# A change to a kernel

A Trainium2 kernel in Tile for eight cores. Each change is traced through the code before it is run; then its result is given, and at the end why.

## The inputs

From the reference program:

~~~python
kernel_name = 'mk_sandwich_d1_jaxref_r4_050e3d'
_drawn_inputs = setup_float32
def setup_float32(seed: int=0):
    np.random.seed(seed)
    _w = jnp.asarray
    def _L0_attn_setup():
        import jax, jax.numpy as jnp
        import numpy as np
        H = 1024
        D = H // 4
        key = jax.random.key(0)
        k1, k2, k3, k4, k5 = jax.random.split(key, 5)
        x = jax.random.normal(k1, (4, 1024, H), dtype=jnp.float32)
        s_in = 1.0 / np.sqrt(H)
        Wqkv = jax.random.normal(k2, (H, 3 * D), dtype=jnp.float32) * s_in
        bqkv = jax.random.normal(k3, (3 * D,), dtype=jnp.float32) * 0.01
        Wo = jax.random.normal(k4, (D, H), dtype=jnp.float32) * (1.0 / np.sqrt(D))
        bo = jax.random.normal(k5, (H,), dtype=jnp.float32) * 0.01
        return {'x': x, 'Wqkv': Wqkv, 'bqkv': bqkv, 'Wo': Wo, 'bo': bo}
    _L0_attn_in = _L0_attn_setup()
    def _L0_ffn_setup():
        import jax, jax.numpy as jnp
        import numpy as np
        D = 1024
        F = 2752
        B, S = (4, 512)
        key = jax.random.key(0)
        k_x, k_g, k_u, k_d = jax.random.split(key, 4)
        scale = 0.02
        return {'x': jax.random.normal(k_x, (B, S, D), dtype=jnp.float32), 'W_gate': jax.random.normal(k_g, (F, D), dtype=jnp.float32) * scale, 'W_up': jax.random.normal(k_u, (F, D), dtype=jnp.float32) * scale, 'W_down': jax.random.normal(k_d, (D, F), dtype=jnp.float32) * scale}
    _L0_ffn_in = _L0_ffn_setup()
    _d = {'L0_attn_x': _L0_attn_in['x'], 'L0_attn_Wqkv': _L0_attn_in['Wqkv'], 'L0_attn_bqkv': _L0_attn_in['bqkv'], 'L0_attn_Wo': _L0_attn_in['Wo'], 'L0_attn_bo': _L0_attn_in['bo'], 'L0_ffn_W_gate': _L0_ffn_in['W_gate'], 'L0_ffn_W_up': _L0_ffn_in['W_up'], 'L0_ffn_W_down': _L0_ffn_in['W_down']}
    _x0 = _d['L0_attn_x']
    _d['L0_attn_x'] = jax.random.normal(jax.random.fold_in(jax.random.key(0), 1), (1, 2048, 1024), dtype=_x0.dtype)
    del _x0
    return _d
def setup_float32(seed=0):
    import zlib
    import numpy as np
    out = dict(_drawn_inputs(seed))
    spreads = {}
    factors = {}
    for name, (base, spread) in spreads.items():
        noise = np.random.default_rng([zlib.crc32(name.encode()), seed]).standard_normal(out[name].shape)
        drawn = base * np.exp(spread * noise) if base else spread * noise
        out[name] = jnp.asarray(drawn.astype(out[name].dtype))
    for name, factor in factors.items():
        out[name] = (out[name] * factor).astype(out[name].dtype)
    return out
def setup_inputs():
    return {k: jnp.asarray(v).astype(jnp.bfloat16) for k, v in setup_float32(0).items()}
~~~

## The kernel

This version passes the check below.

~~~python
import contextlib
from concourse import mybir
from concourse.libnrt import get_dma_mask_from_physical, logical_to_physical_core_id
from concourse.libnrt import PhysicalAddress
from concourse.masks import make_identity
BF = mybir.dt.bfloat16
F32 = mybir.dt.float32
ACT = mybir.ActivationFunctionType
ALU = mybir.AluOpType
AX = mybir.AxisListType
CORES = ("core_a", "core_b", "hbm")
GROUP = [list(range(8))]
P = 128
NT = 22
CH = [0, 8, 14, 22]
D1 = 11
EPS = 1e-5
OUT_ENGINES = 8
def input_shard_spec():
    return {
        "L0_attn_x": (None, CORES, None),
        "L0_ffn_W_gate": (None, CORES),
        "L0_ffn_W_up": (None, CORES),
        "L0_ffn_W_down": (CORES, None),
    }
def route_to_first(arm):
    first = arm.logical - arm.logical % 8
    dst = logical_to_physical_core_id(first, arm.node_id_4 & 1, trn_type="TRN2")
    mask = get_dma_mask_from_physical(arm.pa.phys, dst)
    taken = [e for e in range(16) if mask >> e & 1][-OUT_ENGINES:]
    assert len(taken) == OUT_ENGINES
    pa = PhysicalAddress.from_phys(dst, node_id=arm.node_id_4)
    return pa, sum(1 << e for e in taken)
def kernel(tc, ins, outs):
    nc = tc.nc
    out = outs[0]
    x_in = ins["L0_attn_x"]
    wqkv_in, bqkv_in = ins["L0_attn_Wqkv"], ins["L0_attn_bqkv"]
    wo_in, bo_in = ins["L0_attn_Wo"], ins["L0_attn_bo"]
    wg_in, wu_in, wd_in = ins["L0_ffn_W_gate"], ins["L0_ffn_W_up"], ins["L0_ffn_W_down"]
    ET = mybir.EngineType
    def after(inst, earlier, why):
        tc.add_manual_dep(inst.ins, earlier.ins.name,
                          mybir.DependencyInfo(mybir.DependencyClass.Sync, mybir.DependencyReason.DATA), reason=why)
    es = contextlib.ExitStack()
    with es:
        keep = es.enter_context(tc.sbuf_pool(name="keep", bufs=1))
        natp = es.enter_context(tc.sbuf_pool(name="natp", bufs=1))
        ps_s = es.enter_context(tc.psum_pool(name="ps_s", bufs=4))
        ps_t = es.enter_context(tc.psum_pool(name="ps_t", bufs=2))
        ps_a = es.enter_context(tc.psum_pool(name="ps_a", bufs=2))
        ev_g = keep.tile([P, 8, 2752], BF, name="ev_g")
        ev_u = keep.tile([P, 8, 2752], BF, name="ev_u")
        ev_d = keep.tile([P, 8, NT, P], BF, name="ev_d")
        ev_k = keep.tile([P, 8, 2, 256], BF, name="ev_k")
        ev_v = keep.tile([P, 8, 2, 256], BF, name="ev_v")
        wt1 = keep.tile([P, 2, D1 * P], BF, name="wt1")
        wt2 = keep.tile([P, 2, D1 * P], BF, name="wt2")
        nat2 = keep.tile([P, NT * P], BF, name="nat2")
        xb = keep.tile([P, 2, 1024], BF, name="xb")
        qt = keep.tile([P, 2, 256], BF, name="qt")
        vst = keep.tile([P, 2, 256], BF, name="vst")
        bo2 = keep.tile([2, 1024], BF, name="bo2")
        bv = keep.tile([P, 256], BF, name="bv")
        bqk_b = keep.tile([P, 4], BF, name="bqk_b")
        bqk = keep.tile([P, 4], F32, name="bqk")
        ident = keep.tile([P, P], BF, name="ident")
        mhalf = keep.tile([P, 1], F32, name="mhalf")
        stats = keep.tile([P, 2, 12], F32, name="stats")
        mv = keep.tile([P, 2, 3, 2], F32, name="mv")
        rs = keep.tile([P, 2, 3, 1], F32, name="rs")
        mx = keep.tile([P, 2, 7], F32, name="mx")
        sm = keep.tile([P, 2, 8], F32, name="sm")
        hl = keep.tile([P, 2, 2], BF, name="hl")
        cv = keep.tile([P, 2, 4], F32, name="cv")
        wo = natp.tile([P, 2, 1024], BF, tag="wo", name="wo")
        nat0 = natp.tile([P, NT * P], BF, tag="n0", name="nat0")
        nat1 = natp.tile([P, NT * P], BF, tag="n1", name="nat1")
        xn = wt2[:, :, 0:1024]
        es.enter_context(tc.manual_schedule(engines={ET.PE, ET.Activation, ET.DVE, ET.Pool, ET.SP}))
        def flat(ap):
            return ap.rearrange("p a b -> p (a b)")
        def load_nat(dst, src, c, at=0):
            j0, j1 = CH[c], min(CH[c + 1], 21)
            done = nc.sync.dma_start(out=dst[:, (j0 - at) * P:(j1 - at) * P].rearrange("p (j d) -> p j d", j=j1 - j0),
                                     in_=src[0:2688, :].rearrange("(p j) d -> p j d", j=21)[:, j0:j1, :])
            if c == 2:
                nc.sync.dma_start(out=dst[0:64, (21 - at) * P:(22 - at) * P], in_=src[2688:2752, :])
            return done
        def ln_half(t, h, src, eps=None):
            nc.vector.bn_stats(stats[:, t, 6 * h:6 * h + 6], src)
            if h == 1 and eps is None:
                nc.vector.tensor_scalar_add(stats[:, t, 2:3], stats[:, t, 2:3], 1024.0 * EPS)
            elif h == 1:
                nc.vector.tensor_tensor(out=stats[:, t, 2:3], in0=stats[:, t, 2:3], in1=eps, op=ALU.add)
        def inv_sqrt(dst, src):
            nc.gpsimd.tensor_tensor(out=dst, in0=src, in1=mhalf[:], op=ALU.pow)
        def ln_finish(t, i):
            nc.vector.bn_aggr(mv[:, t, i, :], stats[:, t, :])
            inv_sqrt(rs[:, t, i, :], mv[:, t, i, 1:2])
        def transpose8(dst, src_blocks, copies, pool=ps_t, tag="pt"):
            n = len(src_blocks) // len(copies)
            pt = pool.tile([P, 8, P], BF, tag=tag, name="pt")
            for j, s in enumerate(src_blocks):
                nc.tensor.transpose(pt[:, j, :], s, ident[:])
            for i, copy in enumerate(copies):
                copy(dst[:, i * n:(i + 1) * n, :], pt[:, i * n:(i + 1) * n, :])
        coll = tc.collective(
            replica_groups=GROUP, shared_outs=[ev_k[:], ev_v[:], ev_g[:], ev_u[:], ev_d[:]], sems=12)
        def bcast(i, dst, src):
            inc = cc.remote_dma_broadcast_einops(dst, src, remote_sem=cc.sems[i], repeat="R p f -> S p R f")
            cc.wait_inc(cc.sems[i], inc, acquire=[dst])
        with tc.sbuf_pool(name="early", bufs=1) as ep:
            wqkv = ep.tile([P, 8, 768], BF, name="wqkv")
            xnT = ep.tile([P, 8, 256], BF, name="xnT")
            kst = ep.tile([P, 2, 256], BF, name="kst")
            wq_src = wqkv_in.rearrange("(k p) f -> p k f", p=P)
            def load_w(c):
                nc.sync.dma_start(out=wqkv[:, :, c * 256:(c + 1) * 256], in_=wq_src[:, :, c * 256:(c + 1) * 256])
            for t in range(2):
                for eng, hs in ((nc.sync, slice(0, 512)), (nc.scalar, slice(512, 1024))):
                    eng.dma_start(out=xb[:, t, hs], in_=x_in[0, t * P:(t + 1) * P, hs])
            load_nat(nat0, wg_in, 0)
            load_nat(nat1, wu_in, 0)
            load_w(1)
            load_w(0)
            load_w(2)
            load_nat(nat0, wg_in, 1)
            wo_load = nc.sync.dma_start(out=wo[:], in_=wo_in.rearrange("(k p) c -> p k c", p=P))
            load_nat(nat1, wu_in, 1)
            nc.scalar.dma_start(out=bqk_b[:], in_=bqkv_in[0:512].rearrange("(k p) -> p k", p=P))
            nc.scalar.dma_start(out=bv[:], in_=bqkv_in[512:768].unsqueeze(0).broadcast_to([P, 256]))
            nc.scalar.dma_start(out=bo2[:], in_=bo_in[:].unsqueeze(0).broadcast_to([2, 1024]))
            nc.vector.memset(kst[:], 0.0)
            warm = ps_s.tile([P, 512], F32, tag="s", name="warm")
            def warm_up(n):
                for i in range(n):
                    nc.tensor.matmul(warm[:], lhsT=kst[:, 0, 0:P], rhs=flat(kst[:]), start=True, stop=True)
            warm_up(9)
            make_identity(nc, ident[:])
            nc.gpsimd.memset(mhalf[:], -0.5)
            cc = coll.__enter__()
            def gu_part(slot, natt, c, copy, pool=ps_t, tag="pt", at=0):
                lo, hi = CH[c], CH[c + 1]
                for j0 in range(lo, hi, 8):
                    j1 = min(j0 + 8, hi)
                    pt = pool.tile([P, 8, P], BF, tag=tag, name="pt")
                    for j in range(j0, j1):
                        if j < 21:
                            nc.tensor.transpose(pt[:, j - j0, :], natt[:, (j - at) * P:(j - at + 1) * P], ident[:])
                        else:
                            nc.tensor.transpose(pt[:, j - j0, 0:64], natt[0:64, (j - at) * P:(j - at + 1) * P],
                                                ident[0:64, 0:64])
                    n = min(j1 * P, 2752) - j0 * P
                    done = copy(slot[:, (j0 - lo) * P:(j0 - lo) * P + n], flat(pt[:])[:, 0:n])
                return done
            def gu_send(slot, sem, ev, c):
                lo, hi = CH[c], CH[c + 1]
                w = min(hi * P, 2752) - lo * P
                bcast(sem, ev[:, :, lo * P:lo * P + w], slot[:, 0:w])
            gu_part(wt1[:, 0, :], nat0, 0, nc.scalar.copy, ps_a, "acc")
            gu_part(wt1[:, 1, :], nat1, 0, nc.scalar.copy, ps_a, "acc")
            ln_half(0, 0, xb[:, 0, 0:512])
            ln_half(0, 1, xb[:, 0, 512:1024])
            ln_half(1, 0, xb[:, 1, 0:512])
            ln_finish(0, 0)
            ln_half(1, 1, xb[:, 1, 512:1024])
            ln_finish(1, 0)
            nc.gpsimd.tensor_copy(bqk[:], bqk_b[:])
            for t in range(2):
                nc.vector.tensor_scalar(out=xn[:, t, :], in0=xb[:, t, :], scalar1=mv[:, t, 0, 0:1],
                                        scalar2=rs[:, t, 0, :], op0=ALU.subtract, op1=ALU.mult)
            for t in range(2):
                transpose8(xnT[:, :, t * P:(t + 1) * P], [xn[:, t, k * P:(k + 1) * P] for k in range(8)],
                           [nc.vector.tensor_copy])
            for t in range(2):
                kps = ps_s.tile([P, 2, P], F32, tag="s", name="kps")
                for dh in range(2):
                    for k in range(8):
                        nc.tensor.matmul(kps[:, dh, :], lhsT=wqkv[:, k, 256 + dh * P:256 + (dh + 1) * P],
                                         rhs=xnT[:, k, t * P:(t + 1) * P], start=(k == 0), stop=(k == 7))
                for dh in range(2):
                    kdone = nc.scalar.activation(kst[:, t, dh * P:(dh + 1) * P], kps[:, dh, :], ACT.Identity,
                                                 bias=bqk[:, 2 + dh:3 + dh])
                bcast(t, ev_k[:, :, t, :], kst[:, t, :])
            after(wo_load, kdone, "K first")
            for dh in range(2):
                qps = ps_s.tile([P, 256], F32, tag="s", name="qps")
                for k in range(8):
                    nc.tensor.matmul(qps[:], lhsT=wqkv[:, k, dh * P:(dh + 1) * P],
                                     rhs=xnT[:, k, :], start=(k == 0), stop=(k == 7))
                nc.scalar.activation(qt[:, dh, :], qps[:], ACT.Identity, bias=bqk[:, dh:dh + 1])
            def value_rows(t):
                vps = ps_a.tile([P, 256], F32, tag="acc", name="vps")
                for k in range(8):
                    nc.tensor.matmul(vps[:], lhsT=xnT[:, k, t * P:(t + 1) * P],
                                     rhs=wqkv[:, k, 512:768], start=(k == 0), stop=(k == 7))
                nc.vector.tensor_tensor(out=vst[:, t, :], in0=vps[:], in1=bv[:], op=ALU.add)
                bcast(2 + t, ev_v[:, :, t, :], vst[:, t, :])
            value_rows(0)
            def one_bank():
                return ps_s.tile([P, 512], F32, tag="s", name="s")
            def scores(t, i):
                s = one_bank()
                for dh in range(2):
                    nc.tensor.matmul(s[:], lhsT=qt[:, dh, t * P:(t + 1) * P],
                                     rhs=ev_k[:, 2 * i:2 * i + 2, :, dh * P:(dh + 1) * P],
                                     start=(dh == 0), stop=(dh == 1))
                return s
            def row_max(t, i, s):
                nc.vector.reduce_max(mx[:, t, i:i + 1], s[:], axis=AX.X)
                if i == 1:
                    nc.vector.tensor_scalar(out=mx[:, t, 4:5], in0=mx[:, t, 0:1], scalar1=mx[:, t, 1:2],
                                            scalar2=-1.0 / 16.0, op0=ALU.max, op1=ALU.mult)
                elif i > 1:
                    nc.vector.scalar_tensor_tensor(out=mx[:, t, 8 - i:9 - i], in0=mx[:, t, i:i + 1], scalar=-1.0 / 16.0,
                                                   in1=mx[:, t, 4:5] if i == 2 else mx[:, t, 6:7],
                                                   op0=ALU.mult, op1=ALU.min)
            sA, prA, sB, prB = [], [], [], []
            for i in range(4):
                sA.append(scores(0, i))
                row_max(0, i, sA[i])
            value_rows(1)
            gu_send(wt1[:, 0, :], 4, ev_g, 0)
            gu_send(wt1[:, 1, :], 5, ev_u, 0)
        lp = es.enter_context(tc.sbuf_pool(name="late", bufs=1, reuse_waits="tile"))
        prT = lp.tile([P, 16, P], BF, tag="prT", name="prT")
        oT = lp.tile([P, 2, P], BF, name="oT")
        denT = lp.tile([2, P], BF, name="denT")
        att = [None, None]
        x2 = [None, None]
        def exps(t, c, s):
            pr = lp.tile([P, 1024], BF, tag="pr", bufs=2, name="pr")
            for b in range(2):
                i = 2 * c + b
                nc.scalar.activation(pr[:, b * 512:(b + 1) * 512], s[i][:], ACT.Exp, bias=mx[:, t, 4 + c:5 + c],
                                     scale=1.0 / 16.0, accum_out=sm[:, t, i:i + 1])
            return pr
        def rescale(t, pr):
            nc.vector.tensor_scalar_mul(pr[:], pr[:], sm[:, t, 4:5])
        def factor(t):
            nc.scalar.activation(sm[:, t, 4:5], mx[:, t, 4:5], ACT.Exp, bias=mx[:, t, 5:6], scale=-1.0)
        def filler(n, pool=ps_t, tag="pt"):
            pt = pool.tile([P, 512], F32, tag=tag, name="filler")
            for i in range(n):
                nc.tensor.matmul(pt[:], lhsT=qt[:, 0, 0:P], rhs=flat(qt[:]), start=True, stop=True)
        def prob_T(g, pr, copies, pool=ps_t, tag="pt"):
            transpose8(prT[:, 8 * g:8 * g + 8, :], [pr[:, j * P:(j + 1) * P] for j in range(8)], copies, pool, tag)
        def denominators(t):
            den, part = sm[:, t, 5:6], sm[:, t, 7:8]
            nc.vector.tensor_tensor(out=part, in0=sm[:, t, 2:3], in1=sm[:, t, 3:4], op=ALU.add)
            nc.vector.tensor_tensor(out=den, in0=sm[:, t, 0:1], in1=sm[:, t, 1:2], op=ALU.add)
            yield
            nc.vector.scalar_tensor_tensor(out=den, in0=den, scalar=sm[:, t, 4:5], in1=part,
                                           op0=ALU.mult, op1=ALU.add)
            yield
            nc.vector.tensor_copy(hl[:, t, 0:1], den)
            nc.vector.scalar_tensor_tensor(out=sm[:, t, 6:7], in0=den, scalar=1024.0 * EPS, in1=den,
                                           op0=ALU.mult, op1=ALU.mult)
            yield
            nc.vector.tensor_tensor(out=hl[:, t, 1:2], in0=den, in1=hl[:, t, 0:1], op=ALU.subtract)
            nc.vector.tensor_scalar_mul(part, sm[:, t, 6:7], -1.0 / 1024.0)
            yield
        def den_row(t, copy, pool=ps_t, tag="pt"):
            dps = pool.tile([P, P], F32, tag=tag, name="dps")
            nc.tensor.matmul(dps[0:2, :], lhsT=hl[:, t, :], rhs=ident[:], start=True, stop=True)
            copy(denT[:], dps[0:2, :])
        def values(ops, copies, first=0, between=None):
            for dh in range(2):
                for i in range(16):
                    kb = (first + i) % 16
                    if between is not None and dh == 1 and i == 12:
                        between()
                    nc.tensor.matmul(ops[dh], lhsT=ev_v[:, kb // 2, kb % 2, dh * P:(dh + 1) * P],
                                     rhs=prT[:, kb, :], start=(i == 0), stop=(i == 15))
            for dh in range(2):
                copies[dh](oT[:, dh, :], ops[dh])
        def project(z):
            for h in range(2):
                hs = slice(h * 512, (h + 1) * 512)
                nc.tensor.matmul(z[h], lhsT=denT[:], rhs=bo2[:, hs], start=True, stop=False)
                for dh in range(2):
                    nc.tensor.matmul(z[h], lhsT=oT[:, dh, :], rhs=wo[:, dh, hs], start=False, stop=(dh == 1))
            return z
        def norm_steps(t, z):
            x2[t] = lp.tile([P, 1024], F32, name=f"x2_{t}")
            r1, mean1 = rs[:, t, 1, :], mv[:, t, 1, 0:1]
            for h in range(2):
                ln_half(t, h, z[h], eps=sm[:, t, 6:7])
                yield "moments"
            ln_finish(t, 1)
            yield "normed"
            for h in range(2):
                hs = slice(h * 512, (h + 1) * 512)
                nc.vector.scalar_tensor_tensor(out=x2[t][:, hs], in0=z[h], scalar=mean1, in1=xb[:, t, hs],
                                               op0=ALU.subtract, op1=ALU.mult, accum_out=cv[:, t, h:h + 1])
                yield "products"
            nc.vector.tensor_scalar(out=cv[:, t, 2:3], in0=cv[:, t, 0:1], scalar1=cv[:, t, 1:2],
                                    scalar2=2.0 / 1024.0, op0=ALU.add, op1=ALU.mult)
            nc.vector.tensor_scalar_add(cv[:, t, 3:4], mv[:, t, 0, 1:2], 1.0)
            yield "cov"
            nc.vector.scalar_tensor_tensor(out=cv[:, t, 2:3], in0=r1, scalar=sm[:, t, 7:8], in1=cv[:, t, 2:3],
                                           op0=ALU.mult, op1=ALU.add)
            nc.vector.scalar_tensor_tensor(out=mv[:, t, 2, 0:1], in0=mean1, scalar=r1, in1=mv[:, t, 0, 0:1],
                                           op0=ALU.mult, op1=ALU.add)
            yield "small"
            nc.vector.scalar_tensor_tensor(out=mv[:, t, 2, 1:2], in0=cv[:, t, 2:3], scalar=r1, in1=cv[:, t, 3:4],
                                           op0=ALU.mult, op1=ALU.add)
            inv_sqrt(rs[:, t, 2, :], mv[:, t, 2, 1:2])
            for h in range(2):
                hs = slice(h * 512, (h + 1) * 512)
                nc.vector.scalar_tensor_tensor(out=x2[t][:, hs], in0=z[h], scalar=r1,
                                               in1=xb[:, t, hs], op0=ALU.mult, op1=ALU.add)
                yield "residual"
            xn2 = lp.tile([P, 1024], BF, tag="pr", bufs=2, name="xn2")
            nc.vector.tensor_scalar(out=xn2[:], in0=x2[t][:], scalar1=mv[:, t, 2, 0:1],
                                    scalar2=rs[:, t, 2, :], op0=ALU.subtract, op1=ALU.mult)
            yield "applied"
            if t == 0:
                att[0] = lp.tile([P, 8, P], BF, name="xn2T0")
            else:
                att[1] = n1b[:, CH[2] * P:CH[2] * P + 1024].rearrange("p (k r) -> p k r", k=8)
            transpose8(att[t][:, :, :], [xn2[:, k * P:(k + 1) * P] for k in range(8)],
                       [nc.vector.tensor_copy, nc.scalar.copy])
            nc.vector.tensor_scalar(out=mx[:, t, 0:1], in0=mv[:, t, 1, 0:1], scalar1=rs[:, t, 1, :],
                                    scalar2=-1.0, op0=ALU.mult, op1=ALU.mult)
            yield "transposed"
            nc.scalar.activation(x2[t][:], x2[t][:], ACT.Identity, bias=mx[:, t, 0:1])
            yield "shifted"
        prA.append(exps(0, 0, sA))
        factor(0)
        prA.append(exps(0, 1, sA))
        filler(3)
        for i in range(2):
            sB.append(scores(1, i))
        rescale(0, prA[0])
        for g in range(2):
            prob_T(g, prA[g], [nc.vector.tensor_copy])
        for i in range(2, 4):
            sB.append(scores(1, i))
        den0, den1 = denominators(0), denominators(1)
        next(den0)
        row_max(1, 0, sB[0])
        next(den0)
        row_max(1, 1, sB[1])
        next(den0)
        next(den0)
        values([ps_a.tile([P, P], F32, tag="acc", name="ops")[:] for _ in range(2)],
               [nc.scalar.copy, nc.vector.tensor_copy], between=lambda: den_row(0, nc.vector.tensor_copy))
        prB.append(exps(1, 0, sB))
        row_max(1, 2, sB[2])
        zA = project([ps_t.tile([P, 512], F32, tag="pt", name="z")[:] for _ in range(2)])
        chain0, chain1 = norm_steps(0, zA), None
        row_max(1, 3, sB[3])
        factor(1)
        prB.append(exps(1, 1, sB))
        def run(chain, to):
            while next(chain, to) != to:
                pass
        run(chain0, "normed")
        def evac_later(*args):
            pending.append(args)
        pending = []
        gu_part(wt2[:, 0, :], nat0, 1, evac_later, ps_s, "s")
        prob_T(1, prB[1], [nc.scalar.copy], ps_a, "acc")
        rescale(1, prB[0])
        prob_T(0, prB[0], [nc.scalar.copy], ps_a, "acc")
        nc.scalar.copy(*pending.pop())
        gu_send(wt2[:, 0, :], 6, ev_g, 1)
        next(den1)
        run(chain0, "products")
        next(den1)
        run(chain0, "products")
        next(den1)
        run(chain0, "cov")
        next(den1)
        run(chain0, "residual")
        gu_part(wt2[:, 1, :], nat1, 1, evac_later, ps_a, "acc")
        opsB = [one_bank()[:, 0:P] for _ in range(2)]
        values(opsB, [nc.scalar.copy, nc.scalar.copy], first=8)
        nc.scalar.copy(*pending.pop())
        den_row(1, nc.scalar.copy, ps_a, "acc")
        run(chain0, "transposed")
        zB = project([one_bank()[:] for _ in range(2)])
        chain1 = norm_steps(1, zB)
        last = natp.tile([P, 2, 1024], BF, tag="wo", name="last")
        natc = [last[:, i, :] for i in range(2)]
        load_nat(natc[0], wg_in, 2, at=CH[2])
        load_nat(natc[1], wu_in, 2, at=CH[2])
        nc.sync.dma_start(out=nat2[:, 0:2752], in_=wd_in[:, :])
        gu_send(wt2[:, 1, :], 7, ev_u, 1)
        ht = natp.tile([P, NT * P], BF, tag="n0", name="ht")
        n1b = natp.tile([P, NT * P], BF, tag="n1", name="n1b")
        def hid(t, j):
            return n1b[:, j * P:(j + 1) * P] if t == 1 and j < CH[2] else ht[:, j * P:(j + 1) * P]
        def gate_up(t, jp):
            gu = ps_a.tile([P, 4, P], F32, tag="acc", name="gu")
            for q, ev in ((0, ev_g), (2, ev_u)):
                for jj in range(2):
                    j = jp + jj
                    f0 = min(j * P, 2752 - P)
                    for k in range(8):
                        nc.tensor.matmul(gu[:, q + jj, :], lhsT=ev[:, k, f0:f0 + P],
                                         rhs=att[t][:, k, :], start=(k == 0), stop=(k == 7))
            th = lp.tile([P, 2, P], F32, tag="th", bufs=2, name="th")
            src = n1b if t == 1 and jp < CH[2] else ht
            dst = src[:, jp * P:(jp + 2) * P].rearrange("p (a b) -> p a b", b=P)
            nc.scalar.activation(th[:], gu[:, 0:2, :], ACT.Tanh, scale=0.5)
            nc.vector.scalar_tensor_tensor(out=th[:], in0=th[:], scalar=1.0, in1=gu[:, 0:2, :],
                                           op0=ALU.add, op1=ALU.mult)
            nc.vector.tensor_tensor(out=dst, in0=th[:], in1=gu[:, 2:4, :], op=ALU.mult)
        def d_part(c):
            lo, hi = (0, D1) if c == 0 else (D1, NT)
            if c == 1:
                nc.vector.memset(wt2[0:64, c, 10 * P:11 * P], 0.0)
            for j0 in range(lo, hi, 8):
                j1 = min(j0 + 8, hi)
                pt = ps_t.tile([P, 8, P], BF, tag="pt", name="pt")
                for j in range(j0, j1):
                    if j < 21:
                        src = nat2[:, 0:2688].rearrange("d (p j) -> d j p", j=21)[:, j, :]
                        nc.tensor.transpose(pt[:, j - j0, :], src, ident[:])
                    else:
                        nc.tensor.transpose(pt[:, j - j0, :], nat2[:, 2624:2752], ident[:])
                full = min(j1, 21) - j0
                nc.scalar.mul(wt2[:, c, (j0 - lo) * P:(j0 - lo + full) * P], flat(pt[:, 0:full, :]), 0.5)
                if j1 == NT:
                    nc.scalar.mul(wt2[64:P, c, 10 * P:11 * P], pt[64:P, full, :], 0.5)
            bcast(10 + c, ev_d[:, :, lo:hi, :].rearrange("p r t d -> p r (t d)"), wt2[:, c, :])
        def down(t):
            y = []
            for h in range(2):
                y.append(ps_s.tile([P, 512], F32, tag="s", name="y"))
                for j in range(NT):
                    nc.tensor.matmul(y[h][:], lhsT=hid(t, j),
                                     rhs=ev_d[:, 4 * h:4 * h + 4, j, :], start=(j == 0), stop=(j == NT - 1))
                ln_half(t, h, y[h][:])
            return y
        def finish_steps(t, y):
            ln_finish(t, 0)
            zy = lp.tile([P, 1024], F32, tag="prT", name="zy")
            nc.vector.tensor_scalar_mul(mx[:, t, 1:2], mv[:, t, 0, 0:1], -1.0)
            quarters = [slice(q * 256, (q + 1) * 256) for q in range(4)]
            for qs in quarters[:2]:
                nc.vector.tensor_scalar(out=zy[:, qs], in0=y[0][:, qs], scalar1=mv[:, t, 0, 0:1], scalar2=None,
                                        op0=ALU.subtract)
            nc.scalar.activation(zy[:, 512:1024], y[1][:], ACT.Identity, bias=mx[:, t, 1:2])
            yield
            yo = lp.tile([P, 1024], BF, tag="pr", bufs=2, name="yo")
            orow = out[0].rearrange("(r t p) d -> t p r d", r=8, t=2)[t]
            for qs in quarters:
                nc.vector.scalar_tensor_tensor(out=yo[:, qs], in0=zy[:, qs], scalar=rs[:, t, 0, :],
                                               in1=x2[t][:, qs], op0=ALU.mult, op1=ALU.add)
            lands = [ev_k[:, :, 0, :], ev_k[:, :, 1, :], ev_v[:, :, 0, :], ev_v[:, :, 1, :]]
            parts = [(0, 0, 64), (0, 64, P), (1, 0, P), (2, 0, P), (3, 0, P)]
            with tc.collective(replica_groups=GROUP, shared_outs=[ev_k[:], ev_v[:]], sems=len(parts),
                               alternate_barrier_sems=True) as co:
                for arm in tc.SwitchCoreId([ET.Pool], n=256):
                    pa, mask = route_to_first(arm)
                    rank = arm.logical % 8
                    for i, (q, p0, p1) in enumerate(parts):
                        co.remote_dma(lands[q][p0:p1, rank], yo[p0:p1, quarters[q]], remote_sem=co.sems[i],
                                      pid=pa.pnc, routing_id=pa.rid, dma_engine_mask=mask)
                    if rank == 0:
                        for i, (q, p0, p1) in enumerate(parts):
                            co.wait_inc(co.sems[i], 8 * OUT_ENGINES, acquire=[lands[q][p0:p1]])
            for q, p0, p1 in parts:
                nc.sync.dma_start(out=orow[p0:p1, :, quarters[q]], in_=lands[q][p0:p1])
            yield
        def gate_up_chunk(t, c, between=()):
            between = list(between)
            for jp in range(CH[c], CH[c + 1], 2):
                gate_up(t, jp)
                if between:
                    between.pop(0)()
            for rest in between:
                rest()
        def steps(chain, n):
            def go():
                for _ in range(n):
                    next(chain, None)
            return go
        def both(a, b):
            def go():
                a()
                b()
            return go
        def third_g():
            gu_part(wt1[:, 0, :], natc[0], 2, nc.scalar.copy, at=CH[2])
            gu_send(wt1[:, 0, :], 8, ev_g, 2)
        def third_u():
            gu_part(wt1[:, 1, :], natc[1], 2, nc.scalar.copy, at=CH[2])
            gu_send(wt1[:, 1, :], 9, ev_u, 2)
        gate_up_chunk(0, 0, [steps(chain1, 2)] * 4)
        gate_up_chunk(0, 1, [steps(chain1, 2), third_g, both(steps(chain1, 1), third_u)])
        gate_up_chunk(1, 0, [both(steps(chain0, 9), steps(chain1, 9)), lambda: d_part(0), lambda: d_part(1)])
        gate_up_chunk(1, 1)
        coll.__exit__(None, None, None)
        gate_up_chunk(0, 2)
        fin0 = finish_steps(0, down(0))
        next(fin0)
        gate_up_chunk(1, 2, [steps(fin0, 1), steps(fin0, 9)])
        for _ in finish_steps(1, down(1)):
            pass
~~~

## The check

Each version is built for the chip and then run in the instruction-level simulator with its race detector on. The run must end, and the outputs must be finite and agree with the reference within bounds. A version can fail by a data race, a semaphore race, a deadlock, NaN or inf, wrong values, a read of memory that it has not written, or a refusal by the build. The simulator fills memory that was never written with NaN and refuses most reads of bytes that still belong to an earlier tile. Tile gives a tile its slot at its first write; tiles of one tag take their slots in the order in which the code first writes them, while other ready work may be reordered; a deadlock over slots is found when the kernel is built.

## Change 1, to the kernel above

~~~diff
--- before.py
+++ after.py
@@ -15,6 +15,7 @@
 CH = [0, 8, 14, 22]
 D1 = 11
 EPS = 1e-5
+STEPS = [(0, 64, 2), (64, 32, 1), (96, 32, 1)]
 OUT_ENGINES = 8
 def input_shard_spec():
     return {
@@ -59,9 +60,9 @@
         nat2 = keep.tile([P, NT * P], BF, name="nat2")
         xb = keep.tile([P, 2, 1024], BF, name="xb")
         qt = keep.tile([P, 2, 256], BF, name="qt")
-        vst = keep.tile([P, 2, 256], BF, name="vst")
+        vst = keep.tile([P, 2, 256], BF, tag="vst", name="vst")
         bo2 = keep.tile([2, 1024], BF, name="bo2")
-        bv = keep.tile([P, 256], BF, name="bv")
+        bv = keep.tile([P, 256], BF, tag="bv", name="bv")
         bqk_b = keep.tile([P, 4], BF, name="bqk_b")
         bqk = keep.tile([P, 4], F32, name="bqk")
         ident = keep.tile([P, P], BF, name="ident")
@@ -389,6 +390,15 @@
         load_nat(natc[1], wu_in, 2, at=CH[2])
         nc.sync.dma_start(out=nat2[:, 0:2752], in_=wd_in[:, :])
         gu_send(wt2[:, 1, :], 7, ev_u, 1)
+        folds = {64: keep.tile([P, P], F32, tag="bv", name="fold"), 32: None}
+        tail = keep.tile([P, P + 32], F32, tag="vst", name="tail")
+        folds[32] = tail[:, 0:P]
+        for rows, fold in folds.items():
+            same = fold[:].rearrange("p (b c) -> p b c", c=rows)
+            for g in range(P // rows):
+                ps = slice(g * rows, (g + 1) * rows)
+                nc.gpsimd.tensor_scalar_mul(same[ps], ident[ps, ps].unsqueeze(1).broadcast_to([rows, P // rows, rows]),
+                                            1.0 / 1024.0)
         ht = natp.tile([P, NT * P], BF, tag="n0", name="ht")
         n1b = natp.tile([P, NT * P], BF, tag="n1", name="n1b")
         def hid(t, j):
@@ -436,37 +446,100 @@
                                      rhs=ev_d[:, 4 * h:4 * h + 4, j, :], start=(j == 0), stop=(j == NT - 1))
                 ln_half(t, h, y[h][:])
             return y
-        def finish_steps(t, y):
-            ln_finish(t, 0)
-            zy = lp.tile([P, 1024], F32, tag="prT", name="zy")
-            nc.vector.tensor_scalar_mul(mx[:, t, 1:2], mv[:, t, 0, 0:1], -1.0)
-            quarters = [slice(q * 256, (q + 1) * 256) for q in range(4)]
-            for qs in quarters[:2]:
-                nc.vector.tensor_scalar(out=zy[:, qs], in0=y[0][:, qs], scalar1=mv[:, t, 0, 0:1], scalar2=None,
-                                        op0=ALU.subtract)
-            nc.scalar.activation(zy[:, 512:1024], y[1][:], ACT.Identity, bias=mx[:, t, 1:2])
+        lands = [ev_k[:, :, 0, :], ev_k[:, :, 1, :], ev_v[:, :, 0, :], ev_v[:, :, 1, :]]
+        lands_b = [flat(wt1[:])[:, 0:2048], flat(wt2[:])[:, 0:2048], nat2[:, 0:2048], flat(xb[:])]
+        lands_b = [land.rearrange("p (r c) -> p r c", r=8) for land in lands_b]
+        zy = lp.tile([P, 4, 256], F32, tag="prT", name="zy")
+        def to_first(co, sem, land, src):
+            for arm in tc.SwitchCoreId([ET.Pool], n=256):
+                pa, mask = route_to_first(arm)
+                rank = arm.logical % 8
+                co.remote_dma(land[:, rank], src, remote_sem=sem, pid=pa.pnc, routing_id=pa.rid, dma_engine_mask=mask)
+                if rank == 0:
+                    co.wait_inc(sem, 8 * OUT_ENGINES, acquire=[land])
+        out_coll = tc.collective(replica_groups=GROUP, shared_outs=[ev_k[:], ev_v[:], wt1[:], wt2[:], nat2[:], xb[:]],
+                                 sems=8, alternate_barrier_sems=True)
+        def finish_steps(y):
+            ln_finish(0, 0)
+            nc.vector.tensor_scalar_mul(mx[:, 0, 1:2], mv[:, 0, 0, 0:1], -1.0)
+            yield
+            for q in range(4):
+                nc.scalar.activation(zy[:, q, :], y[q // 2][:, (q % 2) * 256:(q % 2 + 1) * 256], ACT.Identity,
+                                     bias=mx[:, 0, 1:2])
             yield
             yo = lp.tile([P, 1024], BF, tag="pr", bufs=2, name="yo")
-            orow = out[0].rearrange("(r t p) d -> t p r d", r=8, t=2)[t]
-            for qs in quarters:
-                nc.vector.scalar_tensor_tensor(out=yo[:, qs], in0=zy[:, qs], scalar=rs[:, t, 0, :],
-                                               in1=x2[t][:, qs], op0=ALU.mult, op1=ALU.add)
-            lands = [ev_k[:, :, 0, :], ev_k[:, :, 1, :], ev_v[:, :, 0, :], ev_v[:, :, 1, :]]
-            parts = [(0, 0, 64), (0, 64, P), (1, 0, P), (2, 0, P), (3, 0, P)]
-            with tc.collective(replica_groups=GROUP, shared_outs=[ev_k[:], ev_v[:]], sems=len(parts),
-                               alternate_barrier_sems=True) as co:
-                for arm in tc.SwitchCoreId([ET.Pool], n=256):
-                    pa, mask = route_to_first(arm)
-                    rank = arm.logical % 8
-                    for i, (q, p0, p1) in enumerate(parts):
-                        co.remote_dma(lands[q][p0:p1, rank], yo[p0:p1, quarters[q]], remote_sem=co.sems[i],
-                                      pid=pa.pnc, routing_id=pa.rid, dma_engine_mask=mask)
-                    if rank == 0:
-                        for i, (q, p0, p1) in enumerate(parts):
-                            co.wait_inc(co.sems[i], 8 * OUT_ENGINES, acquire=[lands[q][p0:p1]])
-            for q, p0, p1 in parts:
-                nc.sync.dma_start(out=orow[p0:p1, :, quarters[q]], in_=lands[q][p0:p1])
-            yield
+            orow = out[0].rearrange("(r t p) d -> t p r d", r=8, t=2)[0]
+            for q in range(4):
+                qs = slice(q * 256, (q + 1) * 256)
+                nc.vector.scalar_tensor_tensor(out=yo[:, qs], in0=zy[:, q, :], scalar=rs[:, 0, 0, :],
+                                               in1=x2[0][:, qs], op0=ALU.mult, op1=ALU.add)
+                if q % 2:
+                    yield
+            for q in range(4):
+                to_first(co, co.sems[q], lands[q], yo[:, q * 256:(q + 1) * 256])
+            for q in range(4):
+                nc.sync.dma_start(out=orow[:, :, q * 256:(q + 1) * 256], in_=lands[q])
+            yield
+        def residual_in_steps():
+            x2s = natp.tile([P, 1024], F32, tag="wo", name="x2s")
+            for i, (r0, n, _) in enumerate(STEPS):
+                w, at = n * 8, r0 * 8
+                for g in range(P // n):
+                    nc.sync.dma_start(out=x2s[g * n:(g + 1) * n, at:at + w], in_=x2[1][r0:r0 + n, g * w:(g + 1) * w])
+            return x2s
+        def down_in_steps(x2s):
+            yo = lp.tile([P, 1024], BF, tag="pr", bufs=2, name="yo")
+            orow = out[0].rearrange("(k t r) c -> t r k c", k=8, t=2)[1]
+            sent = iter(range(4))
+            def multiply(step, y, j0, j1):
+                r0, n, _ = STEPS[step]
+                w = n * 8
+                for j in range(j0, j1):
+                    for g in range(P // n):
+                        lo = g * w // P
+                        nc.tensor.matmul(y[g * n:(g + 1) * n, 0:w], lhsT=hid(1, j)[:, r0:r0 + n],
+                                         rhs=ev_d[:, lo:lo + w // P, j, :], start=(j == 0), stop=(j == NT - 1),
+                                         tile_position=(0, g * n))
+            def moments(step, y):
+                at, w = STEPS[step][0] * 8, STEPS[step][1] * 8
+                m = tail[:, P + 8 * step:P + 8 * step + 8]
+                nc.scalar.activation(yo[:, at:at + w], y[:, 0:w], ACT.Square, accum_out=m[:, 1:2])
+                nc.vector.reduce_sum(m[:, 0:1], y[:, 0:w], axis=AX.X)
+            def norm(step, y):
+                r0, n, sends = STEPS[step]
+                at, w = r0 * 8, n * 8
+                m = tail[:, P + 8 * step:P + 8 * step + 8]
+                f = ps_t.tile([P, 2], F32, tag="pt", name="f")
+                nc.tensor.matmul(f[:], lhsT=folds[n][:], rhs=m[:, 0:2], start=True, stop=True)
+                minus, var, r = (m[:, i:i + 1] for i in (2, 3, 4))
+                nc.vector.tensor_scalar_mul(minus, f[:, 0:1], -1.0)
+                nc.vector.scalar_tensor_tensor(out=var, in0=minus, scalar=f[:, 0:1], in1=f[:, 1:2],
+                                               op0=ALU.mult, op1=ALU.add)
+                nc.vector.tensor_scalar(out=var, in0=var, scalar1=EPS, scalar2=EPS, op0=ALU.add, op1=ALU.max)
+                inv_sqrt(r, var)
+                z = flat(zy[:])[:, at:at + w]
+                nc.vector.tensor_scalar(out=z, in0=y[:, 0:w], scalar1=minus, scalar2=None, op0=ALU.add)
+                nc.vector.scalar_tensor_tensor(out=yo[:, at:at + w], in0=z, scalar=r, in1=x2s[:, at:at + w],
+                                               op0=ALU.mult, op1=ALU.add)
+                for c in range(0, w, 256):
+                    i = next(sent)
+                    to_first(co, co.sems[4 + i], lands_b[i], yo[:, at + c:at + c + 256])
+                    for g in range(P // n):
+                        eng = nc.sync if g % 2 == 0 else nc.scalar
+                        eng.dma_start(out=orow[r0:r0 + n, :, g * w + c:g * w + c + 256],
+                                      in_=lands_b[i][g * n:(g + 1) * n])
+            last = None
+            for step in range(len(STEPS)):
+                y = ps_s.tile([P, 512], F32, tag="s", name="y")
+                if last is not None:
+                    multiply(step, y, 0, 10)
+                    norm(step - 1, last)
+                    multiply(step, y, 10, NT)
+                else:
+                    multiply(step, y, 0, NT)
+                moments(step, y)
+                last = y
+            norm(len(STEPS) - 1, last)
         def gate_up_chunk(t, c, between=()):
             between = list(between)
             for jp in range(CH[c], CH[c + 1], 2):
@@ -497,8 +570,10 @@
         gate_up_chunk(1, 1)
         coll.__exit__(None, None, None)
         gate_up_chunk(0, 2)
-        fin0 = finish_steps(0, down(0))
+        x2s = residual_in_steps()
+        co = out_coll.__enter__()
+        fin0 = finish_steps(down(0))
         next(fin0)
-        gate_up_chunk(1, 2, [steps(fin0, 1), steps(fin0, 9)])
-        for _ in finish_steps(1, down(1)):
-            pass
+        gate_up_chunk(1, 2, [steps(fin0, 1), steps(fin0, 1), steps(fin0, 9)])
+        down_in_steps(x2s)
+        out_coll.__exit__(None, None, None)
~~~

### Trace

1. The hunks, in order.
 - `STEPS` is new: (row start, rows, sends) = (0,64,2), (64,32,1), (96,32,1).
 - `vst` and `bv` get explicit tags in `keep`.
 - `folds` and `tail` take the `bv` and `vst` slots. Pool writes them.
 - `finish_steps` now serves t=0 only and sends four whole quarters. `zy` becomes one shared tile. `to_first` and `out_coll` (8 semaphores) are new.
 - `lands_b` adds landing areas on `wt1`, `wt2`, `nat2` and `xb`.
 - `residual_in_steps` fills `x2s` (tag `wo`). `down_in_steps` replaces the second half's `down`/`finish_steps`, using `ps_s`, `ps_t`, `yo`, and semaphores 4 to 7.
 - The tail of the kernel enters `out_coll` once and exits it once.

2. Slots. `bv` is 256 x 2 = 512 bytes and `fold` is 128 x 4 = 512. `vst` is 1024 bytes and `tail` is 160 x 4 = 640. The last reader of `bv` is the add in `value_rows(1)`, and the last reader of `vst` is `bcast(3, ...)`. Both precede the fold writes. `x2s` is 4096 bytes, as are `wo` and `last`; `last` is last read by `third_u` in `gate_up_chunk(0, 1, ...)`, before `residual_in_steps`. `zy` is 4096 bytes, as is `prT`. No pool grows.

3. Fold contents. For rows=64, g runs 0..1, and `same[ps]` has shape [64, 2, 64], matching the broadcast of `ident[ps, ps]`. For rows=32, g runs 0..3 with shape [32, 4, 32]. So fold[k, m] = 1/1024 where k and m agree modulo rows, and all 128 columns are written. The operands are SBUF on Pool, which is legal.

4. Matmul placement. Step 0: n=64, w=512, g=0,1, `lo`=0,4; the output is partitions 0..63 and 64..127. Steps 1 and 2: n=32, w=256, `lo`=0,2,4,6; partitions start at 0, 32, 64, 96, matching `tile_position=(0, g * n)`. Do interleaved groups in one bank destroy each other's sums? Each group owns its own quadrants. The Trainium skill (PSUM) says first_mm clears bits per bank and per 32-partition quadrant, and that groups in different quadrants are independent. Each output is at most 512 fp32, one bank. The sums hold.

5. Statistics. Each partition sums w values, and P/n partitions share a row: 2 x 512 = 4 x 256 = 1024 columns. `f` therefore holds the mean and the mean square. `var` = -mean*mean + meansq, then EPS is added and clamped. In `scalar_tensor_tensor(out=var, in0=minus, scalar=f[:, 0:1], in1=f[:, 1:2])` only `in1` is a PSUM tensor input, since a pointer scalar does not count. `m` columns 0 to 4 are written before their reads. Square's bf16 output goes to the `yo` columns of its own step, later overwritten; its accumulator output is F32.

6. Residual layout. `at` is 0, 512, 768 with widths 512, 256, 256, covering 1024 columns. Partition g*n+r holds row r0+r, columns g*w onward, in `y`, `x2s` and `yo` alike. `x2[1]` is finished: chain1 gets 8, 2, 1 and then 9 steps, which exhausts it. The output view `(k t r) c` gives row k*256 + 128 + r, and columns `g * w + c` of width 256. The mapping is right.

7. Semaphores. Quarters of t=0 use sems 0 to 3. `next(sent)` gives 0, 1 in step 0, 2 in step 1 and 3 in step 2, so sems 4 to 7 each carry one send per core. Each wait is 8 x 8 = 64, the total of eight senders on eight engines. No semaphore is reused within `out_coll`.

8. Deadlock. On rank 0, Pool waits for arrivals before its next `inv_sqrt`; other ranks send without waiting on rank 0 inside the collective. Output DMAs on the scalar queue delay `moments` but depend only on earlier sends. `ps_s` has four buffers and at most two step tiles are live. `f` needs moments of the previous step, which precede it. No cycle appears.

9. Early arrival. Could another core write `wt1` while it is still being sent? `coll.__exit__` precedes `out_coll.__enter__`, and `wt1`, `wt2`, `nat2`, `xb` are in `shared_outs`. Their last local uses (bcasts 8 to 11, `d_part` transposes, chain1's residual) come before the entry. The internals of the collective are not printed, but the declared form covers these buffers.

10. Who writes the landing bytes before they are read? On rank 0 every land gets [P, 256] from each of eight ranks, so all 2048 columns. The output DMA is outside the `SwitchCoreId` arms: `eng.dma_start(out=orow[...], in_=lands_b[i][g * n:(g + 1) * n])` runs on all eight cores. On ranks 1 to 7 nothing arrives, because `to_first` targets only the first core, so those cores read their own old bytes.

11. Are those old bytes written?
 - `ev_k`/`ev_v`: fully, by the broadcasts.
 - `xb`: all 2 x 1024 columns by loads.
 - `nat2[:, 0:2048]`: inside the load of 0:2752.
 - `wt2`: `d_part` writes all 11 blocks of each half (c=1: 8 blocks, 2 blocks, then 64 rows plus the memset of 0:64).
 - `wt1`: `gu_part(wt1[:, 0, :], nat0, 0, ...)` writes CH 0..8, columns 0..1023. `third_g` writes blocks 14..22, width 2752 - 1792 = 960. The same holds for half 1.

12. Each half of `wt1` is 11 x 128 = 1408 columns, so columns 1024..1407 of half 0 are written by nothing. In the flat view, `flat(wt1[:])[:, 0:2048]` covers 0..1407 of half 0 and 0..639 of half 1. Land 0's r=4 (flat 1024..1279) is wholly unwritten, and r=5 (1280..1535) is unwritten for its first 128 columns. No other line writes `wt1`.

13. Consequence: step 0's first send, c=0, i=0, is followed on ranks 1 to 7 by DMAs of never-written bytes, holding NaN, into those ranks' `out`. Rank 0's result is unaffected. Whether the check inspects a copy of such bytes on the other cores is not printed; the stated check counts a read of unwritten memory as a failure. The earlier `lands` were fully written on each core, so this read is new.

14. Weighing: arithmetic, layout, semaphores and slots close. The one finding is the read of `wt1` columns 1024..1407 on seven cores, certain on every schedule. It should be met as a read of unwritten memory, with NaN in those copies as the alternative name. A pass remains possible if only the first core's output matters and plain copies are unchecked. The forecast is a failure of the unwritten-read kind.

Verdict before the run: it reads memory that it has not written, or goes out of bounds (chance of passing: 42 in 100).

### Result

The version read memory that it had not written, or went out of bounds.

~~~text
concourse.bass_interp.WorkerFailure: Worker process crashed during simulation: 2 (exit code 1), 3 (exit code 1), 4 (exit code 1), 5 (exit code 1), 6 (exit code 1), 7 (exit code 1), 8 (exit code 1)
Worker 2 raised RuntimeError: Attempt to read data for sbuf tensor wt1_114 (id: 11) accessed memory that's partially uninitialized
(The other workers' errors are in this exception's `raised`, and on stderr.)
~~~

## Trying a fix

Steps 10, 12 and 13 found it. The message's wt1 is read by workers 2 to 8, the seven cores without arrivals; "partially uninitialized" is columns 1024..1407 of half 0. Those columns need a local write before `out_coll`; the other landing areas are already fully written.

~~~diff
--- before.py
+++ after.py
@@ -141,4 +141,5 @@
             make_identity(nc, ident[:])
             nc.gpsimd.memset(mhalf[:], -0.5)
+            nc.gpsimd.memset(wt1[:, 0, D1 * P - 3 * P:D1 * P], 0.0)
             cc = coll.__enter__()
             def gu_part(slot, natt, c, copy, pool=ps_t, tag="pt", at=0):
~~~

The memset writes the 384 columns between 1024 and 1408, so all 2048 landing columns are written on every core. It precedes both collectives, overlaps no earlier use of `wt1`, and adds no tile or count. The main risk is a hidden fault in the later column-tiled steps or their sends, since the run stopped at the `wt1` read. The semaphore totals and column ranges close, so a pass is expected. Chance of passing: 80 in 100.

The patched version passed the check.

The run confirms that the gap in `wt1` was the only bar to passing; the patched version was not run on a chip. The patch only quiets the check: seven cores still store stale bytes, now with zeros in the gap. It gives up nothing of the change. "Those columns need a local write" is too strong: a wholly written landing area would also serve. So would output DMAs in `down_in_steps` kept to the first core, provided only the first core's output is used. Neither was run.

## Why change 1 failed

A receive buffer that is filled on one core but read on every core must already hold written bytes on the others. Before the change, `lands` lay only in `ev_k` and `ev_v`, which the broadcasts fill on all eight cores.

On a chip the DMA would copy leftover bytes into the other cores' output, while the path to the first core's output is unchanged, so on the printed code only the checker objects, provided the first core's output is the one used; not run.

The trace in hindsight. The forecast was right. Steps 10 to 12 decided it, and their numbers hold when recounted.

Step 8 is loose where it has Pool on rank 0 wait for arrivals before its next `inv_sqrt`: in `down_in_steps` any such wait comes through the scalar queue's output DMAs and `moments`, not from `wait_inc` on Pool. By default `wait_inc` only declares the count and holds no engine; later accesses to the acquired `land` wait, here the output DMAs. Step 13 left open whether unwritten bytes in the other cores' copies count; the result settles that they do. Step 9 leaned on collective internals that are not printed, and the pass of the patched version supports both its conclusion and step 8's, that there is no cycle.

To carry over. When a receive buffer moves onto reused scratch memory and every core reads it although one core receives, check that each core that receives nothing has written every byte of the new view that it reads, gaps between chunks included.
